# A change to a kernel

A Trainium2 kernel in raw Bass. Each change is traced through the code before it is run; then its result is given, and at the end why.

## The inputs

From the reference program:

~~~python
kernel_name = 'mk_gnn_ffn_d1_gnn_r8_e6b54f'
_drawn_inputs = setup_inputs
def setup_inputs(seed: int=0):
    np.random.seed(seed)
    _w = jnp.asarray
    def _rec_inputs():
        import jax
        import jax.numpy as jnp
        _gk = jax.random.key(seed)
        x = -0.0006008 + 1.001 * jax.random.normal(jax.random.fold_in(_gk, 1), (6250, 256), jnp.float32)
        src = jax.random.randint(jax.random.fold_in(_gk, 2), (100000,), 0, 6250, jnp.int32)
        dst = jax.random.randint(jax.random.fold_in(_gk, 3), (100000,), 0, 6250, jnp.int32)
        _o = jnp.argsort(dst, stable=True)
        src = src[_o]
        dst = dst[_o]
        return (x, src, dst)
    x, src, dst = _rec_inputs()
    def _L0_gnn_setup():
        import jax, jax.numpy as jnp
        import numpy as np
        N_NODES = 1250
        N_EDGES = 40000
        D_IN = 256
        D_OUT = 256
        key = jax.random.key(seed)
        k1, k2, k3, k4 = jax.random.split(key, 4)
        x = jax.random.normal(k1, (N_NODES, D_IN), dtype=jnp.float32)
        edge_index = jax.random.randint(k2, (2, N_EDGES), 0, N_NODES, dtype=jnp.int64)
        weight = jax.random.normal(k3, (2 * D_IN, D_OUT), dtype=jnp.float32) / np.sqrt(2 * D_IN)
        bias = jax.random.normal(k4, (D_OUT,), dtype=jnp.float32)
        return {'x': x, 'edge_index': edge_index, 'weight': weight, 'bias': bias}
    _L0_gnn_all = _L0_gnn_setup()
    _L0_gnn_in = {k: v for k, v in _L0_gnn_all.items() if k in ('weight', 'bias')}
    del _L0_gnn_all
    def _L0_ffn_setup():
        import math
        import jax, jax.numpy as jnp
        import numpy as np
        CAPACITY_FACTOR = 1.25
        key = jax.random.key(seed)
        ks = jax.random.split(key, 5)
        B, L, D, F, E = (8, 1024, 256, 1024, 8)
        h = jax.random.normal(ks[0], (B, L, D), dtype=jnp.float32)
        gate_w = jax.random.normal(ks[1], (D, E), dtype=jnp.float32) * 0.02
        gate_b = jnp.zeros((E,), dtype=jnp.float32)
        w1 = jax.random.normal(ks[2], (E, D, F), dtype=jnp.float32) * (1.0 / math.sqrt(D))
        b1 = jnp.zeros((E, F), dtype=jnp.float32)
        w2 = jax.random.normal(ks[3], (E, F, D), dtype=jnp.float32) * (1.0 / math.sqrt(F))
        b2 = jnp.zeros((E, D), dtype=jnp.float32)
        return {'h': h, 'gate_w': gate_w, 'gate_b': gate_b, 'w1': w1, 'b1': b1, 'w2': w2, 'b2': b2}
    _L0_ffn_all = _L0_ffn_setup()
    _L0_ffn_in = {k: v for k, v in _L0_ffn_all.items() if k in ('gate_w', 'gate_b', 'w1', 'b1', 'w2', 'b2')}
    del _L0_ffn_all
    return {'x': x, 'src': src, 'dst': dst, 'L0_gnn_weight': _L0_gnn_in['weight'], 'L0_gnn_bias': _L0_gnn_in['bias'], 'L0_ffn_gate_w': _L0_ffn_in['gate_w'], 'L0_ffn_gate_b': _L0_ffn_in['gate_b'], 'L0_ffn_w1': _L0_ffn_in['w1'], 'L0_ffn_b1': _L0_ffn_in['b1'], 'L0_ffn_w2': _L0_ffn_in['w2'], 'L0_ffn_b2': _L0_ffn_in['b2']}
def setup_inputs(seed=0):
    import zlib
    import numpy as np
    out = dict(_drawn_inputs(seed))
    spreads = {'L0_ffn_gate_b': (0.0, 0.1), 'L0_ffn_b1': (0.0, 0.8), 'L0_ffn_b2': (0.0, 0.8)}
    factors = {}
    for name, (base, spread) in spreads.items():
        noise = np.random.default_rng([zlib.crc32(name.encode()), seed]).standard_normal(out[name].shape)
        drawn = base * np.exp(spread * noise) if base else spread * noise
        out[name] = jnp.asarray(drawn.astype(out[name].dtype))
    for name, factor in factors.items():
        out[name] = (out[name] * factor).astype(out[name].dtype)
    return out
~~~

## The kernel

This version passes the check below. Parts that the changes do not touch are left out, as marked.

~~~python
import numpy as np
import concourse.bass as bass
from concourse import mybir
from contextlib import ExitStack
FP32 = mybir.dt.float32
BF16 = mybir.dt.bfloat16
I32 = mybir.dt.int32
I16 = mybir.dt.int16
ALU = mybir.AluOpType
ACT = mybir.ActivationFunctionType
AX = mybir.AxisListType.X
P = 128
N = 6250
D = 256
E_EDGES = 100000
NB = -(-N // P)
LAST = N - (NB - 1) * P
TQ = 4
QE = TQ * P
QH = 98
NQ = 2 * QH
QS = 4
FULLQ = E_EDGES // QE
TAIL = E_EDGES - FULLQ * QE
# ... lines 25 to 30 stand in the diff
JF = F // P
KD = D // P
CAP = -(-5 * N // (4 * EX))
CH = -(-CAP // P)
SLOTS = CH * P
ROW = 260
C_OFF, C_RSTD, C_GATE, C_NODE = D, D + 1, D + 2, D + 3
EPS = 1e-5
AW = D + 1
TRIPS = NQ // QS
C0 = EX
TABW = 2 * TRIPS + 6
NSLOTS = 2 * TRIPS + EX * CH + 6
RV = EX + 1
DISP_ROWS = EX * SLOTS + P
FAR = 1 << 20
def gnn_moe_layer(nc, x, src, dst, gnn_w, gnn_b, gate_w, gate_b, w1, b1, w2, b2, out):
    ds = bass.ds
    parts_d = nc.dram_tensor("parts_d", (N, NPART * D), BF16, kind="Internal").ap()
    disp_d = nc.dram_tensor("disp_d", (DISP_ROWS, ROW), FP32, kind="Internal").ap()
    ctx = ExitStack()
    with ctx:
        def sb(name, shape, dt):
            return ctx.enter_context(nc.sbuf_tensor(name, shape, dt))
        def pb(name, shape):
            return ctx.enter_context(nc.psum_tensor(name, shape, FP32))
        def sem(name):
            return ctx.enter_context(nc.semaphore(name))
        w1_sb = sb("w1_sb", [P, KD, EX * F], FP32)
        w2_sb = sb("w2_sb", [P, JF, EX * D], FP32)
        acc = sb("acc", [P, NB * AW], FP32)
        ring = sb("ring", [P, 2 * TQ, NPART * D], BF16)
# ... lines 63 to 71 left out
        block0 = sb("block0", [P, NB], FP32)
        node_id = sb("node_id", [P, NB], FP32)
        rev = sb("rev", [P, EX], FP32)
        rev9 = sb("rev9", [P, EX], FP32)
        off1 = sb("off1", [P, NB], FP32)
        rstd1 = sb("rstd1", [P, NB], FP32)
# ... lines 78 to 93 left out
        row = sb("row", [P, ROW], FP32)
# ... lines 95 to 100 left out
        xs = sb("xs", [P, ROW], FP32)
        ys = sb("ys", [P, ROW], FP32)
        b2_b = sb("b2_b", [P, D], FP32)
        hid = sb("hid", [P, F], FP32)
        hid_t = sb("hid_t", [P, JF, P], FP32)
        xc_t = hid_t[:, 0:KD, :]
        node_i = sb("node_i", [P, 1], I32)
        w1_flat = w1_sb[:, :, :].rearrange("p k f -> p (k f)")
        w2_flat = w2_sb[:, :, :].rearrange("p j f -> p (j f)")
# ... lines 110 to 116 stand in the diff
        at = NPART * XW
        dst_i = carve(w2_flat, at, 2 * QE).bitcast(I32)
        src_i = carve(w2_flat, at + 2 * QE, 2 * QE).bitcast(I32)
        dst_f = carve(w2_flat, at + 4 * QE, 2 * QE)
        src_f = carve(w2_flat, at + 6 * QE, 2 * QE)
        dst_m = carve(w2_flat, at + 8 * QE, 2 * QE)
        b1_r = w1_flat[0:EX * JF, 7 * XW:7 * XW + P]
        qmm = carve(w2_flat, at + 10 * QE, 4)
        qmi = carve(w2_flat, at + 10 * QE + 8, 4).bitcast(I32)
        qmf = carve(w2_flat, at + 10 * QE + 16, 4)
        bn1 = carve(w1_flat, 7 * XW + P, XG * 6)
        mv1 = carve(w1_flat, 7 * XW + P + 64, XG * 4)
        nt1 = carve(w1_flat, 7 * XW + P + 128, XG * 4)
        tabs = [carve(w2_flat, at + 10 * QE + 32 + i * 2 * TABW, 2 * TABW)[0:1, :] for i in range(4)]
        one_row = carve(w2_flat, at + 10 * QE + 32 + 8 * TABW, P)[0:1, :]
# ... lines 132 to 136 left out
        stage_clear = sem("stage_clear")
        stage_in = sem("stage_in")
        const_in = sem("const_in")
        b1_in = sem("b1_in")
        consts = sem("consts")
# ... lines 142 to 154 stand in the diff
        edges_t = sem("edges_t")
        edges_copied = sem("edges_copied")
        qblocks = sem("qblocks")
        qrow = sem("qrow")
        qtab_ready = sem("qtab_ready")
# ... lines 160 to 168 left out
        valid_ready = sem("valid_ready")
# ... lines 170 to 190 left out
        x1_out = sem("x1_out")
# ... lines 192 to 206 left out
        res_out = sem("res_out")
        block = ctx.enter_context(nc.Block())
        def chunks(t):
            return t - (C0 - 1)
        @block.sync
# ... lines 212 to 257 stand in the diff
            sp.wait_ge(edges_copied, 5)
            sp.sem_inc(sp_turn, 1)
            def load_weights(e, half):
                if half == 0:
                    for k in range(KD):
                        sp.dma_start(w1_sb[:, k, ds(e * F, F)],
                                     w1[ds(e, 1), k * P:(k + 1) * P, :].rearrange("e p f -> p (e f)")
                                     ).then_inc(weights_in, 16)
                else:
                    for j in range(0, JF, 4):
                        sp.dma_start(w2_sb[:, j:j + 4, ds(e * D, D)],
                                     w2[ds(e, 1), j * P:(j + 4) * P, :].rearrange("e (j p) f -> p (e j) f", p=P)
# ... lines 270 to 272 left out
            last, end, t_reg = (sp.alloc_register(n) for n in ("last_node_slot", "chunk_end", "slot"))
            def next_block(t, known):
                if known is None:
                    sp.load([blk2], ntab[0:1, ds(t, 1)])
                    return sp.snap(sp.snap(blk2, min_val=0, max_val=NB - 2) * P)
                return known * P
            def load_node(t, known=None, rows=P):
# ... lines 280 to 282 left out
                sp.dma_start(xb[0:rows, :], x[ds(b, rows), :]).then_inc(xb_in, 16)
            def load_xs(t):
                sp.sem_inc(sp_turn, 1)
                sp.load(code, ctab[0:1, ds(t, 1), :])
                sp.dma_start(xs[:, :], disp_d[ds(sp.snap(code[0], min_val=0, max_val=EX * SLOTS), P), :]
                             ).then_inc(xs_in, 16)
            def load_ys(t):
                sp.load(code, ctab[0:1, ds(t, 1), :])
                first = sp.snap(code[0], min_val=0, max_val=EX * SLOTS)
                e = sp.snap(code[1], min_val=0, max_val=EX - 1)
                if not isinstance(t, int):
                    sp.wait_ge(res_out, 16 * chunks(t))
                sp.dma_start(ys[:, :], disp_d[ds(first, P), :]).then_inc(ys_in, 16)
                sp.dma_start(b2_b[:, :], b2[ds(e, 1), :].to_broadcast((P, D))).then_inc(ys_in, 16)
# ... lines 297 to 302 stand in the diff
                        sp.load([blk], ntab[0:1, ds(t, 1)])
                    b = sp.snap(sp.snap(blk, min_val=0, max_val=NB - 2) * P) if known is None else known * P
                    sp.wait_ge(x1_ready, t + 1)
                    sp.dma_start(out[ds(b, rows), :], row[0:rows, 0:D]).then_inc(x1_out, 16)
                    if next_node:
# ... lines 308 to 310 left out
                if chunk:
                    sp.wait_ge(code_ready, chunks(t))
                    sp.wait_ge(xc_ready, chunks(t))
                    if prev:
                        sp.sem_inc(sp_turn, 1)
                        sp.wait_ge(disp_out, 16 * t)
                        sp.wait_ge(x1_out, 16 * t)
                    load_xs(t + 1)
                    load_ys(t)
            sp.wait_ge(qtab_ready, 2)
            sp.wait_ge(x1_out, 16)
            sp.sem_inc(sp_turn, 1)
# ... lines 323 to 328 stand in the diff
                trip(t)
            sp.load([last], ends[0:1, 0:1])
            sp.reg_mov(t_reg, TRIPS)
            with sp.While(lambda: sp.snap(t_reg) + 1 < sp.snap(last)):
                trip(sp.snap(t_reg, min_val=TRIPS, max_val=TABW - 4))
                sp.reg_add(t_reg, t_reg, 1)
            trip(sp.snap(t_reg, min_val=TRIPS, max_val=TABW - 4), next_known=NB - 1, next_rows=LAST)
            sp.reg_add(t_reg, t_reg, 1)
            trip(sp.snap(t_reg, min_val=TRIPS, max_val=TABW - 3), known=NB - 1, rows=LAST, next_node=False)
# ... lines 338 to 341 left out
            sp.wait_ge(x1_out, 16 * sp.snap(t_reg))
            sp.wait_ge(ends_ready, 1)
            sp.sem_inc(sp_turn, 1)
            sp.load([end], ends[0:1, 1:2])
            with sp.While(lambda: sp.snap(t_reg) < sp.snap(end)):
                trip(sp.snap(t_reg, min_val=TRIPS, max_val=NSLOTS - 3), node=False, prev=False)
                sp.reg_add(t_reg, t_reg, 1)
            sp.wait_ge(ys_in, 32 * (sp.snap(t_reg) - C0 + 1))
            sp.wait_ge(xs_in, 16 * (sp.snap(t_reg) - C0 + 1))
            sp.sem_inc(sp_turn, 1)
# ... lines 352 to 358 stand in the diff
            pool.memset(seen[:, :], 0.0)
            pool.memset(taken[:, :], 0.0)
            pool.memset(one_row[:, :], 1.0)
            pool.memset(ctab[:, :, 0:1], EX * SLOTS)
            pool.memset(ctab[:, :, 1:2], EX - 1)
# ... lines 364 to 371 stand in the diff
            pool.iota(block0[:, :], [[P, NB]], base=0, channel_multiplier=0, allow_small_or_imprecise_dtypes=True)
            pool.iota(node_id[:, :], [[P, NB]], base=0, channel_multiplier=1, allow_small_or_imprecise_dtypes=True)
            pool.iota(rev[:, :], [[-1, EX]], base=EX, channel_multiplier=0, allow_small_or_imprecise_dtypes=True)
            pool.iota(rev9[:, :], [[-1, EX]], base=EX + RV, channel_multiplier=0,
# ... lines 376 to 379 left out
            pool.affine_select(out=ident[:, :], in_=ident[:, :], compare_op=ALU.not_equal, fill=1.0,
                               base=0, pattern=[[-1, P]], channel_multiplier=1)
            pool.affine_select(out=tri[:, :], in_=tri[:, :], compare_op=ALU.is_ge, fill=0.0,
                               base=0, pattern=[[1, P]], channel_multiplier=-1).then_inc(consts, 1)
            for view, dram in ((gb_sb[:, :], gnn_b.rearrange("(a n) -> a n", a=1).to_broadcast((P, D))),
                               (gateb_sb[:, :], gate_b.rearrange("(a n) -> a n", a=1).to_broadcast((P, EX))),
# ... lines 386 to 391 stand in the diff
                pool.memset(acc[:, g * AC:(g + 1) * AC], 0.0)
                pool.wait_ge(r1_ready, g + 1)
                if g >= 2:
                    pool.wait_ge(parts_out[s], 16 * (g // 2))
                pool.tensor_tensor(
                    out=parts[s][:, :].rearrange("p (b k d) -> p b k d", k=NPART, d=D)[:, :, 2, :],
                    in0=r1[s][:, :].rearrange("p (b d) -> p b d", d=D),
                    in1=r1[s][:, :].bitcast(BF16).rearrange("p (b d t) -> p b d t", d=D, t=2)[:, :, :, 1],
                    op=ALU.subtract).then_inc(low_done, 1)
            pool.wait_ge(parts_out[0], 16 * (NG // 2 + 2))
            pool.wait_ge(parts_out[1], 16 * (NG // 2))
            last, end, t_reg = (pool.alloc_register(n) for n in ("last_node_slot", "chunk_end", "slot"))
            def gather(t, k, j):
# ... lines 405 to 407 left out
                free = pool.snap((t * QS + k) * TQ + j + 1)
                pool.wait_ge(ring_free, free)
                pool.sem_inc(pool_turn, 1)
                pool.indirect_dma_start(
# ... lines 412 to 419 stand in the diff
                    disp_d[:, :], bass.IndirectOffsetOnAxis(ap=slot[0:rows, 0:1], axis=0), row[0:rows, :], None,
                    bounds_check=EX * SLOTS - 1, oob_is_err=False).then_inc(disp_out, 16)
            def results(t):
                pool.wait_ge(res_ready, chunks(t))
                pool.sem_inc(pool_turn, 1)
                pool.indirect_dma_start(
                    out[:, :], bass.IndirectOffsetOnAxis(ap=node_i[:, 0:1], axis=0), ys[:, 0:D], None,
                    bounds_check=N - 1, oob_is_err=False).then_inc(res_out, 16)
            def trip(t, quads=True, prev=True, chunk=True, rows=P):
                for k in range(QS):
                    for j in range(TQ):
# ... lines 431 to 437 stand in the diff
                trip(t, chunk=False)
            with pool.Fori(C0, TRIPS) as t:
                trip(t)
            pool.load([last], ends[0:1, 0:1])
            pool.reg_mov(t_reg, TRIPS)
            with pool.While(lambda: pool.snap(t_reg) < pool.snap(last) + 1):
                trip(pool.snap(t_reg), quads=False)
                pool.reg_add(t_reg, t_reg, 1)
            trip(pool.snap(t_reg), quads=False, rows=LAST)
            pool.reg_add(t_reg, t_reg, 1)
            pool.wait_ge(ends_ready, 1)
            pool.sem_inc(pool_turn, 1)
# ... lines 450 to 454 left out
            pool.wait_ge(res_out, 16 * (pool.snap(t_reg) - C0 + 1))
        @block.scalar
        def _(act):
            def rsqrt_start(to, of, tmp):
                act.activation(tmp, of, ACT.Ln)
                act.drain()
# ... lines 461 to 484 stand in the diff
                            act.activation(to[:, h * QH:(h + 1) * QH, :].rearrange("p q j -> p j q"),
# ... lines 486 to 491 stand in the diff
            def prepare_node(t, known=None):
                act.wait_ge(xb_in, 16 * (t + 1))
                act.wait_ge(deg_ready, t + 1)
                act.activation(cat[:, 0:D], xb[:, :], ACT.Identity, scale=rstd1[:, ds(known, 1)],
                               bias=off1[:, ds(known, 1)])
                act.activation(cat[:, D:2 * D], acc[:, ds(known * AW, D)], ACT.Identity, scale=sm[:, 21:22]
                               ).then_inc(cat_ready, 1)
            def trip(t, node=True, prev=True, chunk=True, known=None):
                c = chunks(t)
                if node and known is None:
                    act.load([blk], ntab[0:1, ds(t, 1)])
                    known = act.snap(blk, min_val=0, max_val=NB - 2)
                if prev:
                    act.wait_ge(xl_ps, t + 1)
                    act.activation(cat_t[:, 0:KD, :], ps_a[:, 0:KD, :], ACT.Copy).then_inc(xlt_ready, 1)
                if node:
                    prepare_node(t, known)
                if chunk:
                    act.wait_ge(xs_in, 16 * c)
                    act.activation(hid[:, 0:D], xs[:, 0:D], ACT.Identity, scale=xs[:, C_RSTD:C_RSTD + 1],
                                   bias=xs[:, C_OFF:C_OFF + 1]).then_inc(xc_ready, 1)
                    act.load(code, ctab[0:1, ds(t, 1), :])
                    e = act.snap(code[1], min_val=0, max_val=EX - 1)
                if node:
                    act.wait_ge(cat_ps, t + 1)
                    act.activation(cat_t[:, :, :], ps_a[:, :, :], ACT.Copy).then_inc(catt_ready, 1)
                if chunk:
                    act.wait_ge(xc_ps, c)
                    act.activation(xc_t, ps_t[:, 0:KD, :], ACT.Copy).then_inc(xct_ready, 1)
                if prev:
                    act.wait_ge(logit_ready, t + 1)
                    act.activation(g8[:, 1, :], g8[:, 0, :], ACT.Exp, bias=sm[:, 16:17],
                                   accum_out=sm[:, 17:18]).then_inc(exp_ready, 1)
                if node:
# ... lines 526 to 529 left out
                    rsqrt_start(sm[:, 2:3], sm[:, 0:1], sm[:, 1:2]).then_inc(norm_ready, 1)
                if chunk:
                    for h in range(2):
                        act.wait_ge(hid_ps, 2 * c - 1 + h)
                        act.activation(hid[:, h * 512:(h + 1) * 512], ps_h[:, h * 512:(h + 1) * 512],
                                       ACT.Copy).then_inc(hid_ready, 1)
                if chunk:
                    for h in range(2):
                        act.wait_ge(hidt_ps, 2 * c - 1 + h)
                        for j in range(h * 4, h * 4 + 4):
                            done = act.activation(hid_t[:, j, :], ps_t[:, j, :], ACT.Relu,
                                                  bias=b1_t[:, ds(e * JF + j, 1)])
                        done.then_inc(hidt_ready, 1)
                if node:
                    act.wait_ge(var2_ready, t + 1)
                    rsqrt_start(sm[:, 12:13], sm[:, 10:11], sm[:, 11:12]).then_inc(ln2_ready, 1)
                if node:
                    act.wait_ge(stat2_ready, t + 1)
                    act.activation(cat[:, D:2 * D], row[:, 0:D], ACT.Identity, scale=row[:, C_RSTD:C_RSTD + 1],
                                   bias=row[:, C_OFF:C_OFF + 1]).then_inc(xl_ready, 1)
            with act.Fori(0, C0) as t:
                trip(t, chunk=False)
            with act.Fori(C0, TRIPS) as t:
                trip(t)
            act.load([last], ends[0:1, 0:1])
            act.reg_mov(t_reg, TRIPS)
            with act.While(lambda: act.snap(t_reg) < act.snap(last)):
                trip(act.snap(t_reg, min_val=0, max_val=TABW - 3))
                act.reg_add(t_reg, t_reg, 1)
            trip(act.snap(t_reg, min_val=0, max_val=TABW - 2), known=NB - 1)
# ... lines 560 to 568 left out
        def _(pe):
            pe.sem_inc(ring_free, 2 * TQ)
            pe.sem_inc(xl_ps, 1)
            pe.sem_inc(y_ready, 1)
            pe.sem_inc(visit_done, 2)
            pe.wait_ge(consts, 1)
            pe.wait_ge(stage_f, 1)
            for m, staged in enumerate((dst_f, src_f)):
                for h in range(2):
                    if m or h:
                        pe.wait_ge(edges_copied, 2 * m + h)
                    for j in range(TQ):
                        last = pe.transpose(ps_a[:, j, 0:QH], staged[0:QH, h * QE + j * P:h * QE + (j + 1) * P],
                                            ident[0:QH, 0:QH])
                    last.then_inc(edges_t, 1)
            pe.wait_ge(b1_in, 16)
            pe.wait_ge(edges_copied, 4)
            pe.transpose(ps_a[:, 0, 0:EX * JF], b1_r, ident[0:EX * JF, 0:EX * JF]).then_inc(edges_t, 1)
            pe.wait_ge(qblocks, 1)
            for m in range(4):
                last = pe.matmul(ps_b[0:1, m * QH:(m + 1) * QH], qmf[0:QH, m:m + 1], ident[0:QH, 0:QH],
                                 start=True, stop=True)
            last.then_inc(qrow, 1)
# ... lines 592 to 600 left out
            last, end, t_reg = (pe.alloc_register(m) for m in ("last_node_slot", "chunk_end", "slot"))
            pe.wait_ge(qtab_ready, 2)
            def visit(t, k, s, final, between=()):
                ps = ps_q[s]
                for j in range(TQ):
                    pe.wait_ge(gathered[(k % 2) * TQ + j], 16 * (2 * t + k // 2 + 1))
                    for part in range(NPART):
                        mm = pe.matmul(ps[:, 0:D], sel[:, s, j, :],
# ... lines 609 to 611 left out
                    if final:
                        mm.then_inc(ring_free, 1)
                    mm = pe.matmul(ps[:, D:AW], sel[:, s, j, :], ones_bf[:, :], start=False,
                                   stop=(j == TQ - 1), skip_group_check=True)
                    if j == TQ - 1:
                        mm.then_inc(visit_done, 1)
# ... lines 618 to 631 left out
            def trip(t, quads=True, node=True, prev=True, chunk=True, rows=P):
# ... lines 633 to 673 left out
                def down(js):
                    for j in js:
# ... lines 676 to 681 left out
                        last_ = pe.matmul(ps_b[:, 0:D], hid_t[:, j, :], w2_sb[:, j, ds(expert[0] * D, D)],
# ... lines 683 to 696 left out
                def counts():
                    pe.wait_ge(hot_ready, t + 1)
                    if chunk:
                        pe.wait_ge(y_read, c)
                    pe.matmul(ps_b[:, D:D + EX], tri[0:rows, :], hot[0:rows, :], start=True, stop=True)
                    pe.matmul(ps_b[:, D + EX:D + 2 * EX], ones[0:rows, :], hot[0:rows, :],
# ... lines 703 to 709 left out
                plan = [[steps((prev, gate), (chunk, load_expert)),
                         steps(),
                         steps((node, cat_transposes), (chunk, xc_transposes)),
                         steps()],
                        [steps((node, linear, 0)),
                         steps((node, linear, 1)),
                         steps((chunk, up, 0)),
                         steps()],
                        [steps((prev, counts), (chunk, up, 1), (quads, load_quads)),
                         steps((chunk, hid_transposes, 0)),
                         steps((chunk, hid_transposes, 1)),
                         steps((chunk, down, (0, 1)))],
                        [steps((chunk, down, (2, 3))),
                         steps((chunk, down, (4, 5))),
                         steps((chunk, down, (6, 7))),
# ... lines 725 to 732 left out
            with pe.Fori(0, C0) as t:
                trip(t, chunk=False)
            pe.wait_ge(weights_in, 16 * EX * (KD + JF // 4))
            with pe.Fori(C0, TRIPS) as t:
                trip(t)
            pe.load([last], ends[0:1, 0:1])
            pe.reg_mov(t_reg, TRIPS)
            with pe.While(lambda: pe.snap(t_reg) < pe.snap(last) + 1):
                trip(pe.snap(t_reg, min_val=0, max_val=TABW - 2), quads=False)
                pe.reg_add(t_reg, t_reg, 1)
            trip(pe.snap(t_reg, min_val=0, max_val=TABW - 1), quads=False, node=False, rows=LAST)
# ... lines 744 to 750 left out
        def _(dve):
            def newton(to, v, r, tmp):
                dve.tensor_tensor(tmp, v, r, ALU.mult)
                dve.drain()
                dve.tensor_tensor(tmp, tmp, r, ALU.mult)
                dve.drain()
                dve.tensor_scalar(tmp, tmp, -0.5, 1.5, ALU.mult, ALU.add)
                dve.drain()
                return dve.tensor_tensor(to, tmp, r, ALU.mult)
            def half_newton(v, r, to):
                dve.scalar_tensor_tensor(out=to, in0=v, scalar=r, in1=r, op0=ALU.mult, op1=ALU.mult)
                dve.drain()
                return dve.tensor_scalar(to, to, -0.5, 1.5, ALU.mult, ALU.add)
            dve.sem_inc(acc_done, 1)
            def edge_lists():
# ... lines 766 to 775 stand in the diff
                dve.tensor_reduce(qmm[0:QH, 0:2], dst_f[0:QH, :].rearrange("p (h e) -> p h e", h=2), AX, ALU.min)
                dve.tensor_reduce(qmm[0:QH, 2:4], dst_m[0:QH, :].rearrange("p (h e) -> p h e", h=2), AX, ALU.max)
                dve.drain()
                dve.tensor_copy(qmi[0:QH, :], qmm[0:QH, :])
                dve.drain()
# ... lines 781 to 786 stand in the diff
                                ps_b[0:1, 0:4 * QH].rearrange("o (m q) -> o m q", m=2)).then_inc(qtab_ready, 1)
            def slot_tables():
                count, ta, tb, tc = tabs
                dve.memset(ta[:, :], float(NB))
                dve.drain()
                dve.tensor_reduce(ta[:, 0:TRIPS], ps_b[0:1, 0:NQ].rearrange("o (u k) -> o u k", k=QS), AX, ALU.min)
                dve.drain()
                cur, other = ta, tb
                step = 1
                while step < TRIPS:
                    dve.tensor_tensor(other[:, 0:TABW - step], cur[:, 0:TABW - step], cur[:, step:TABW],
                                      ALU.min)
                    dve.tensor_copy(other[:, TABW - step:TABW], cur[:, TABW - step:TABW])
                    dve.drain()
                    cur, other = other, cur
                    step *= 2
                dve.memset(tc[:, 0:2], 0.0)
                dve.tensor_copy(tc[:, 2:TABW], cur[:, 1:TABW - 1])
                dve.drain()
                dve.tensor_tensor(ta[:, 0:TABW], tc[:, 0:TABW], count[:, 0:TABW], ALU.subtract)
                dve.drain()
                cur, other = ta, tb
                step = 1
                while step < TABW:
                    dve.tensor_tensor(other[:, step:TABW], cur[:, step:TABW], cur[:, 0:TABW - step], ALU.min)
                    dve.tensor_copy(other[:, 0:step], cur[:, 0:step])
                    dve.drain()
                    cur, other = other, cur
                    step *= 2
                dve.memset(other[:, 0:1], 0.0)
                dve.tensor_tensor(other[:, 1:TABW], cur[:, 0:TABW - 1], count[:, 0:TABW - 1], ALU.add)
                dve.drain()
                dve.tensor_copy(ntab[:, :], other[:, 0:TABW])
                dve.tensor_scalar(last_f[:, :], other[:, TRIPS + 1:TRIPS + 2], -1.0, float(TRIPS + NB), ALU.mult, ALU.add)
                dve.tensor_tensor(tc[:, 0:TABW - 1], other[:, 1:TABW], other[:, 0:TABW - 1], ALU.subtract)
                dve.memset(tc[:, TABW - 1:TABW], 0.0)
                dve.drain().then_inc(vrow, 1)
                dve.tensor_copy(ends[:, 0:1], last_f[:, :]).then_inc(qtab_ready, 1)
                dve.wait_ge(valid_ps, 1)
                dve.memset(valid[:, 0:1], 0.0)
                dve.tensor_copy(valid[:, 1:TABW], ps_b[:, 0:TABW - 1])
                dve.drain().then_inc(valid_ready, 1)
# ... lines 829 to 838 stand in the diff
                for b in range(XG):
                    dve.bn_aggr(mv1[:, o + 2 * b:o + 2 * b + 2], bn1[:, b * 6:(b + 1) * 6])
# ... lines 841 to 876 stand in the diff
                dve.tensor_copy(idx[:, k * TQ:(k + 1) * TQ], src_t[:, ds(q, 1), :]).then_inc(idx_ready, 1)
            def select(q, s, b):
                dve.scalar_tensor_tensor(
                    out=sel[:, s, :, :], in0=lane[:, :].rearrange("p (j m) -> p j m", j=1).to_broadcast((P, TQ, P)),
                    scalar=block0[:, ds(b, 1)],
                    in1=dst_t[:, ds(q, 1), :].rearrange("p q j -> p (q j)").rearrange("p (j m) -> p j m", m=1)
                    .to_broadcast((P, TQ, P)),
                    op0=ALU.add, op1=ALU.is_equal).then_inc(sel_ready, 1)
            def add(s, b):
                to = acc[:, ds(b * AW, AW)]
# ... lines 887 to 889 left out
            pending = dve.alloc_register("pending_block")
            regs = [dve.alloc_register(f"quad_blocks{i}") for i in range(2 * QS)]
            next_regs = [dve.alloc_register(f"next_quad_blocks{i}") for i in range(2 * QS)]
            dve.reg_mov(n, 0)
# ... lines 894 to 899 stand in the diff
            def select_quad(t, k):
                dve.reg_mov(b, regs[2 * k])
                with dve.While(lambda: dve.snap(b) < dve.snap(regs[2 * k + 1])):
                    to = dve.snap(b, min_val=0, max_val=NB - 1)
# ... lines 904 to 907 left out
                    add((k + 1) % 2, dve.snap(pending, min_val=0, max_val=NB - 1))
# ... lines 909 to 911 left out
                to = dve.snap(b, min_val=0, max_val=NB - 1)
# ... lines 913 to 916 left out
            def add_last(t, k):
                dve.wait_ge(visit_done, dve.snap(n) + 2)
                add((k + 1) % 2, dve.snap(pending, min_val=0, max_val=NB - 1))
# ... lines 920 to 922 left out
            def block_of(t, known):
                if known is None:
                    dve.load([blk], ntab[0:1, ds(t, 1)])
                    return dve.snap(blk, min_val=0, max_val=NB - 2)
                return known
            def prepare_node(t, known=None):
                c = block_of(t, known)
                dve.tensor_copy(sm[:, 26:27], node_id[:, ds(c, 1)])
                dve.tensor_scalar(sm[:, 21:22], acc[:, ds(c * AW + D, 1)], 1.0, None, ALU.max)
# ... lines 932 to 943 left out
            def finish_row(t):
                def s0():
                    dve.wait_ge(count_ps, t + 1)
                    dve.tensor_tensor(g8[:, 6, :], ps_b[:, D:D + EX], seen[:, :], ALU.add)
                    dve.tensor_scalar(sm[:, 24:25], sm[:, 19:20], float(-SLOTS), float((EX + RV) * SLOTS - 1),
                                      ALU.mult, ALU.add)
                def s1():
                    dve.tensor_tensor(g8[:, 6, :], g8[:, 6, :], hot[:, :], ALU.mult)
# ... lines 952 to 954 left out
                def s3():
                    dve.tensor_scalar(sm[:, 23:24], sm[:, 22:23], float(CAP), float(EX * SLOTS), ALU.is_gt, ALU.mult)
# ... lines 957 to 960 left out
            def new_row(t):
# ... lines 962 to 964 left out
                dve.tensor_tensor(sm[:, 4:5], sm[:, 3:4], sm[:, 2:3], ALU.mult)
                dve.drain()
                dve.wait_ge(x1_out, 16 * (t + 1))
                dve.wait_ge(disp_out, 16 * (t + 1))
                dve.scalar_tensor_tensor(out=row[:, 0:D], in0=ps_a[:, 0:KD, :].rearrange("p k d -> p (k d)"), scalar=sm[:, 4:5], in1=xb[:, :],
                                         op0=ALU.mult, op1=ALU.add)
                dve.tensor_copy(row[:, C_NODE:C_NODE + 1], sm[:, 26:27])
                dve.drain().then_inc(xb_free, 1)
                dve.tensor_tensor(row[:, 0:D], row[:, 0:D], gb_sb[:, :], ALU.add).then_inc(x1_ready, 1)
                dve.drain()
                dve.bn_stats(bn[:, :], row[:, 0:D])
# ... lines 976 to 979 left out
            def normalise_row(t):
                dve.wait_ge(ln2_ready, t + 1)
                half_newton(sm[:, 10:11], sm[:, 12:13], sm[:, 13:14])
                dve.tensor_scalar(sm[:, 14:15], sm[:, 8:9], sm[:, 12:13], -1.0, ALU.mult, ALU.mult)
# ... lines 984 to 1010 left out
            def choose(t, whole=True):
# ... lines 1012 to 1036 left out
                def s8():
                    dve.sem_inc(code_ready, 1)
                return [s0, s1, s2, s3, s4, s5, s6, s7, s8]
            def result(t, node):
# ... lines 1041 to 1062 left out
                def s7():
                    dve.sem_inc(res_ready, 1)
# ... lines 1065 to 1154 left out
~~~

## The check

Each version is built for the chip and then run in the instruction-level simulator with its race detector on. The run must end, and the outputs must be finite and agree with the reference within bounds. A version can fail by a data race, a semaphore race, a deadlock, NaN or inf, wrong values, a read of memory that it has not written, or a refusal by the build. The simulator fills memory that was never written with NaN and refuses most reads of bytes that still belong to an earlier tile.

## Change 1, to the kernel above

~~~diff
--- before.py
+++ after.py
@@ -25,6 +25,7 @@
 PAD_DST = 16383
 NPART = 3
 XG = 7
+XA = 5
 NG = NB // XG
 EX = 8
 F = 1024
@@ -110,7 +111,10 @@
         def carve(flat, at, n):
             return flat[:, at:at + n]
         XW = XG * D
-        xin = [carve(w1_flat, s * XW, XW) for s in (0, 1, 6)]
+        ring_flat = ring[:, :, :].rearrange("p k d -> p (k d)").bitcast(FP32)
+        xin = [carve(w1_flat, s * XW, XW) for s in (0, 1, 6, 8)]
+        xin += [carve(w2_flat, w2_flat.shape[1] - (s + 1) * XW, XW) for s in range(2)]
+        xin += [carve(ring_flat, 0, XW)]
         xn = [carve(w1_flat, (2 + s) * XW, XW) for s in range(2)]
         r1 = [carve(w1_flat, (4 + s) * XW, XW) for s in range(2)]
         parts = [carve(w2_flat, s * NPART * XW // 2, NPART * XW // 2).bitcast(BF16) for s in range(2)]
@@ -142,13 +146,16 @@
         pool_step = sem("pool_step")
         pool_turn = sem("pool_turn")
         sp_turn = sem("sp_turn")
-        xin_in = [sem(f"xin_in{s}") for s in range(3)]
-        xin_used = sem("xin_used")
+        xin_in = [sem(f"xin_in{g}") for g in range(NG)]
         var1_ready = sem("var1_ready")
         ln1_ready = sem("ln1_ready")
-        xn_ready = sem("xn_ready")
+        rstd_ready = sem("rstd_ready")
+        xn_dve = sem("xn_dve")
+        xn_act = sem("xn_act")
         r1_ready = sem("r1_ready")
         hi_copied = sem("hi_copied")
+        mid_copied = sem("mid_copied")
+        fill_out = sem("fill_out")
         low_done = sem("low_done")
         parts_out = [sem(f"parts_out{s}") for s in range(2)]
         stage_f = sem("stage_f")
@@ -212,46 +219,42 @@
         def _(sp):
             def load_x(g):
                 blocks = XG if g < NG - 1 else XG - 1
-                sp.dma_start(xin[g % 3][:, 0:blocks * D].rearrange("p (b d) -> p b d", d=D),
+                sp.dma_start(xin[g][:, 0:blocks * D].rearrange("p (b d) -> p b d", d=D),
                              x[ds(g * (XG * P), blocks * P), :].rearrange("(b p) d -> p b d", p=P)
-                             ).then_inc(xin_in[g % 3], 16)
+                             ).then_inc(xin_in[g], 16)
                 if g == NG - 1:
-                    sp.dma_start(xin[g % 3][0:LAST, (XG - 1) * D:XG * D], x[(NB - 1) * P:N, :]
-                                 ).then_inc(xin_in[g % 3], 16)
+                    sp.dma_start(xin[g][0:LAST, (XG - 1) * D:XG * D], x[(NB - 1) * P:N, :]
+                                 ).then_inc(xin_in[g], 16)
             def store_parts(g, s, blocks):
                 sp.dma_start(parts_d[ds(g * (XG * P), blocks * P), :].rearrange("(b p) d -> p b d", p=P),
                              parts[s][:, 0:blocks * NPART * D].rearrange("p (b d) -> p b d", d=NPART * D)
                              ).then_inc(parts_out[s], 16)
             load_x(0)
-            load_x(1)
             sp.wait_ge(stage_clear, 1)
             for dram, staged in ((dst, dst_i), (src, src_i)):
                 sp.dma_start(staged[0:QH, 0:QE],
                              dram[0:QH * QE].rearrange("(p e) -> p e", e=QE)).then_inc(stage_in, 16)
                 sp.dma_start(staged[0:FULLQ - QH, QE:2 * QE],
                              dram[QH * QE:FULLQ * QE].rearrange("(p e) -> p e", e=QE)).then_inc(stage_in, 16)
-                sp.dma_start(staged[FULLQ - QH:FULLQ - QH + 1, QE:QE + TAIL],
-                             dram[FULLQ * QE:E_EDGES].rearrange("(p e) -> p e", p=1)).then_inc(stage_in, 16)
-            sp.dma_start(b1_r, b1.rearrange("e (j p) -> (e j) p", p=P)).then_inc(b1_in, 16)
-            load_x(2)
+            for g in range(1, NG):
+                load_x(g)
+            def fill_block(i):
+                sp.dma_start(disp_d[0:EX * SLOTS, :].rearrange("(e i p) c -> i p e c", p=P, i=CH)[ds(i, 1), :, :, :]
+                             .rearrange("i p e c -> p (i e) c"),
+                             ys[:, :].rearrange("p (a c) -> p a c", a=1).to_broadcast((P, EX, ROW))
+                             ).then_inc(fill_out, 16)
             for g in range(NG):
                 s = g % 2
-                if g + 3 < NG:
-                    sp.wait_ge(xin_used, g + 1)
-                    load_x(g + 3)
                 sp.wait_ge(low_done, g + 1)
-                sp.wait_ge(hi_copied, g + 1)
+                sp.wait_ge(mid_copied, g + 1)
                 if g < NG - 1:
                     store_parts(g, s, XG)
                 else:
                     store_parts(g, s, XG - 1)
                     sp.dma_start(parts_d[(NB - 1) * P:N, :],
                                  parts[s][0:LAST, (XG - 1) * NPART * D:XG * NPART * D]).then_inc(parts_out[s], 16)
-                if g == 0:
-                    sp.wait_ge(consts, 1)
-                    sp.dma_start(disp_d.rearrange("(t p) c -> p t c", p=P),
-                                 row[:, :].rearrange("p (a c) -> p a c", a=1).to_broadcast((P, DISP_ROWS // P, ROW))
-                                 ).then_inc(x1_out, 16)
+            sp.wait_ge(consts, 1)
+            sp.dma_start(disp_d[EX * SLOTS:DISP_ROWS, :], ys[:, :]).then_inc(x1_out, 16)
             sp.wait_ge(parts_out[0], 16 * (NG // 2 + 2))
             sp.wait_ge(parts_out[1], 16 * (NG // 2))
             sp.wait_ge(valid_ready, 1)
@@ -297,6 +300,7 @@
             def trip(t, node=True, chunk=True, known=None, rows=P, next_known=None, next_rows=P, next_node=True,
                      weights=False, prev=True):
                 if weights:
+                    fill_block(t)
                     load_weights(t, 0)
                 if node:
                     if known is None:
@@ -323,6 +327,7 @@
             load_node(0)
             with sp.Fori(0, C0) as t:
                 trip(t, chunk=False, weights=True)
+            sp.wait_ge(fill_out, 16 * C0)
             load_xs(C0)
             load_ys(C0 - 1)
             with sp.Fori(C0, TRIPS) as t:
@@ -352,7 +357,12 @@
         @block.gpsimd
         def _(pool):
             pool.memset(dst_i[:, :], PAD_DST)
-            pool.memset(src_i[:, :], 0).then_inc(stage_clear, 1)
+            pool.memset(src_i[:, :], 0)
+            pool.memset(xin[NG - 1][:, (XG - 1) * D:XG * D], 0.0).then_inc(stage_clear, 1)
+            for dram, staged in ((dst, dst_i), (src, src_i)):
+                pool.dma_start(staged[FULLQ - QH:FULLQ - QH + 1, QE:QE + TAIL],
+                               dram[FULLQ * QE:E_EDGES].rearrange("(p e) -> p e", p=1)).then_inc(stage_in, 16)
+            pool.dma_start(b1_r, b1.rearrange("e (j p) -> (e j) p", p=P)).then_inc(b1_in, 16)
             pool.memset(ident[:, :], 0.0)
             pool.memset(tri[:, :], 1.0)
             pool.memset(ones[:, :], 1.0)
@@ -364,8 +374,9 @@
             pool.memset(hot[:, :], 0.0)
             pool.memset(sm[:, :], 0.0)
             pool.memset(node_i[:, :], FAR)
-            pool.memset(row[:, 0:C_NODE], 0.0)
-            pool.memset(row[:, C_NODE:C_NODE + 1], float(FAR))
+            pool.memset(row[:, :], 0.0)
+            pool.memset(ys[:, 0:C_NODE], 0.0)
+            pool.memset(ys[:, C_NODE:C_NODE + 1], float(FAR))
             pool.memset(xb[:, :], 0.0)
             pool.memset(ones_bf[:, :], 1.0).then_inc(pool_step, 1)
             pool.iota(lane[:, :], [[1, P]], base=0, channel_multiplier=0, allow_small_or_imprecise_dtypes=True)
@@ -386,6 +397,9 @@
                                (gw_sb[:, :, :], gnn_w.rearrange("(k p) n -> p k n", p=P)),
                                (gatew_sb[:, :, :], gate_w.rearrange("(k p) n -> p k n", p=P))):
                 pool.dma_start(view, dram).then_inc(const_in, 16)
+            pool.wait_ge(stage_in, 16 * 6)
+            pool.tensor_copy(dst_f[0:QH, :], dst_i[0:QH, :])
+            pool.tensor_copy(src_f[0:QH, :], src_i[0:QH, :]).then_inc(stage_f, 1)
             AC = NB * AW // NG
             for g in range(NG):
                 s = g % 2
@@ -412,8 +426,12 @@
                     ring[:, (k % 2) * TQ + j, :], None, parts_d[:, :],
                     bass.IndirectOffsetOnAxis(ap=idx[:, k * TQ + j:k * TQ + j + 1], axis=0)
                 ).then_inc(gathered[(k % 2) * TQ + j], 16)
-            def dispatch(t, rows=P):
+            def dispatch(t, rows=P, fill=False):
                 pool.wait_ge(x1_out, 16)
+                if fill:
+                    pool.sem_inc(pool_turn, 1)
+                    pool.wait_ge(fill_out, 16 * (t + 1))
+                    pool.sem_inc(pool_turn, 1)
                 pool.wait_ge(row_ready, t + 1)
                 pool.sem_inc(pool_turn, 1)
                 pool.indirect_dma_start(
@@ -431,7 +449,7 @@
                         if quads:
                             gather(t, k, j)
                 if prev:
-                    dispatch(t, rows)
+                    dispatch(t, rows, fill=not chunk)
                 if chunk:
                     results(t)
             with pool.Fori(0, C0) as t:
@@ -461,24 +479,39 @@
                 return act.activation(to, tmp, ACT.Exp, scale=-0.5)
             act.preload_act_table_set("natural_log_exp_and_others")
             act.wait_ge(consts, 1)
+            def rstd_start(g):
+                o = (g % 2) * 2 * XG
+                act.wait_ge(var1_ready, g + 1)
+                rsqrt_start(nt1[:, o + XG:o + 2 * XG], mv1[:, o + 1:o + 2 * XG:2], nt1[:, o:o + XG]
+                            ).then_inc(ln1_ready, 1)
+            def parts_view(g):
+                return parts[g % 2][:, :].rearrange("p (b k d) -> p b k d", k=NPART, d=D)
+            def top_half(f32):
+                return f32[:, :].bitcast(BF16).rearrange("p (b d t) -> p b d t", d=D, t=2)[:, :, :, 1]
+            def mid_copy(g):
+                act.wait_ge(r1_ready, g + 1)
+                act.activation(parts_view(g)[:, :, 1, :], top_half(r1[g % 2]), ACT.Copy).then_inc(mid_copied, 1)
+            rstd_start(0)
             for g in range(NG):
                 s = g % 2
-                act.wait_ge(var1_ready, g + 1)
-                o = (g % 2) * 2 * XG
-                rsqrt_start(nt1[:, o + XG:o + 2 * XG], mv1[:, o + 1:o + 2 * XG:2], nt1[:, o:o + XG]
-                            ).then_inc(ln1_ready, 1)
-                view = parts[s][:, :].rearrange("p (b k d) -> p b k d", k=NPART, d=D)
-                act.wait_ge(xn_ready, g + 1)
+                if g + 1 < NG:
+                    rstd_start(g + 1)
+                act.wait_ge(rstd_ready, g + 1)
+                if g >= 2:
+                    act.wait_ge(r1_ready, g - 1)
+                for b in range(XA):
+                    c = g * XG + b
+                    last = act.activation(xn[s][:, b * D:(b + 1) * D], xin[g][:, b * D:(b + 1) * D], ACT.Identity,
+                                          scale=rstd1[:, c:c + 1], bias=off1[:, c:c + 1])
+                last.then_inc(xn_act, 1)
+                act.drain()
+                act.wait_ge(xn_dve, g + 1)
                 if g >= 2:
                     act.wait_ge(parts_out[s], 16 * (g // 2))
-                act.activation(view[:, :, 0, :],
-                               xn[s][:, :].bitcast(BF16).rearrange("p (b d t) -> p b d t", d=D, t=2)[:, :, :, 1],
-                               ACT.Copy)
-                act.wait_ge(r1_ready, g + 1)
-                act.activation(view[:, :, 1, :],
-                               r1[s][:, :].bitcast(BF16).rearrange("p (b d t) -> p b d t", d=D, t=2)[:, :, :, 1],
-                               ACT.Copy).then_inc(hi_copied, 1)
-                if g == 1:
+                act.activation(parts_view(g)[:, :, 0, :], top_half(xn[s]), ACT.Copy).then_inc(hi_copied, 1)
+                if g:
+                    mid_copy(g - 1)
+                if g == 2:
                     for m, to in enumerate((dst_t, src_t)):
                         for h in range(2):
                             act.wait_ge(edges_t, 2 * m + h + 1)
@@ -486,6 +519,8 @@
                                            ps_a[:, :, 0:QH], ACT.Copy).then_inc(edges_copied, 1)
                     act.wait_ge(edges_t, 5)
                     act.activation(b1_t[:, :], ps_a[:, 0, 0:EX * JF], ACT.Copy).then_inc(edges_copied, 1)
+            mid_copy(NG - 1)
+            act.wait_ge(qtab_ready, 2)
             blk = act.alloc_register("node_block")
             code = [act.alloc_register(n) for n in ("chunk_row", "chunk_expert")]
             last, end, t_reg = (act.alloc_register(n) for n in ("last_node_slot", "chunk_end", "slot"))
@@ -766,10 +801,7 @@
                 dve.memset(src_t[:, NQ:NQ + 3, :], 0)
                 dve.memset(dst_t[:, NQ:NQ + 3, :], PAD_DST)
                 dve.memset(ps_q[1][:, 0:AW], 0.0)
-                dve.wait_ge(stage_in, 16 * 6)
-                dve.tensor_copy(dst_f[0:QH, :], dst_i[0:QH, :])
-                dve.tensor_copy(src_f[0:QH, :], src_i[0:QH, :]).then_inc(stage_f, 1)
-                dve.drain()
+                dve.wait_ge(stage_f, 1)
                 dve.scalar_tensor_tensor(out=dst_m[0:QH, :], in0=dst_f[0:QH, :], scalar=float(N), in1=dst_f[0:QH, :],
                                          op0=ALU.is_lt, op1=ALU.mult)
                 dve.drain()
@@ -781,6 +813,7 @@
                 dve.tensor_scalar(qmi[0:QH, :], qmi[0:QH, :], 7, None, ALU.logical_shift_right)
                 dve.drain()
                 dve.tensor_copy(qmf[0:QH, :], qmi[0:QH, :]).then_inc(qblocks, 1)
+            def quad_table():
                 dve.wait_ge(qrow, 1)
                 dve.memset(qtab[0:1, NQ:NQ + QS, :], 0)
                 dve.tensor_copy(qtab[0:1, 0:NQ, :].rearrange("o q m -> o m q"),
@@ -829,10 +862,9 @@
                 dve.memset(ps_b[:, 0:D], 0.0)
                 dve.memset(ps_a[:, :, :], 0.0)
             def stats(g):
-                s = g % 2
-                dve.wait_ge(xin_in[g % 3], 16 * (g // 3 + (1 if g < NG - 1 else 2)))
-                x_g = xin[g % 3][:, :].rearrange("p (b d) -> p b d", d=D)
-                o = s * 2 * XG
+                o = (g % 2) * 2 * XG
+                dve.wait_ge(xin_in[g], 16 * (1 if g < NG - 1 else 2))
+                x_g = xin[g][:, :].rearrange("p (b d) -> p b d", d=D)
                 for b in range(XG):
                     dve.bn_stats(bn1[:, b * 6:(b + 1) * 6], x_g[:, b, :])
                 dve.drain()
@@ -841,36 +873,47 @@
                 dve.drain()
                 dve.tensor_scalar(mv1[:, o + 1:o + 2 * XG:2], mv1[:, o + 1:o + 2 * XG:2], EPS, None,
                                   ALU.add).then_inc(var1_ready, 1)
-            stats(0)
-            for g in range(NG):
+            def rstds(g):
                 s = g % 2
                 o = s * 2 * XG
-                xn_g = xn[s][:, :].rearrange("p (b d) -> p b d", d=D)
-                x_g = xin[g % 3][:, :].rearrange("p (b d) -> p b d", d=D)
-                if g + 1 < NG:
-                    stats(g + 1)
                 dve.wait_ge(ln1_ready, g + 1)
                 newton(rstd1[:, g * XG:(g + 1) * XG], mv1[:, o + 1:o + 2 * XG:2], nt1[:, o + XG:o + 2 * XG],
                        nt1[:, o:o + XG])
                 dve.drain()
+                dve.scalar_tensor_tensor(out=off1[:, g * XG:(g + 1) * XG], in0=mv1[:, o:o + 2 * XG:2], scalar=-1.0,
+                                         in1=rstd1[:, g * XG:(g + 1) * XG], op0=ALU.mult, op1=ALU.mult
+                                         ).then_inc(rstd_ready, 1)
                 if g >= 2:
                     dve.wait_ge(hi_copied, g - 1)
+                for b in range(XA, XG):
+                    c = g * XG + b
+                    mm = dve.tensor_scalar(xn[s][:, b * D:(b + 1) * D], xin[g][:, b * D:(b + 1) * D],
+                                           mv1[:, o + 2 * b:o + 2 * b + 1], rstd1[:, c:c + 1],
+                                           ALU.subtract, ALU.mult)
+                mm.then_inc(xn_dve, 1)
+                dve.drain()
+            def rest(g):
+                s = g % 2
+                dve.wait_ge(xn_act, g + 1)
+                if g >= 2:
+                    dve.wait_ge(mid_copied, g - 1)
                     dve.wait_ge(low_done, g - 1)
-                for b in range(XG):
-                    c = g * XG + b
-                    mm = dve.tensor_scalar(xn_g[:, b, :], x_g[:, b, :], mv1[:, o + 2 * b:o + 2 * b + 1], rstd1[:, c:c + 1],
-                                           ALU.subtract, ALU.mult)
-                mm.then_inc(xn_ready, 1)
-                dve.scalar_tensor_tensor(out=off1[:, g * XG:(g + 1) * XG], in0=mv1[:, o:o + 2 * XG:2], scalar=-1.0,
-                                         in1=rstd1[:, g * XG:(g + 1) * XG], op0=ALU.mult, op1=ALU.mult)
-                dve.drain().then_inc(xin_used, 1)
                 dve.tensor_tensor(r1[s][:, :], xn[s][:, :],
                                   xn[s][:, :].bitcast(BF16).rearrange("p (d t) -> p d t", t=2)[:, :, 1],
                                   ALU.subtract).then_inc(r1_ready, 1)
+            stats(0)
+            stats(1)
+            for g in range(NG):
+                rstds(g)
+                if g:
+                    rest(g - 1)
+                if g + 2 < NG:
+                    stats(g + 2)
                 if g == 1:
                     edge_lists()
-                if g == 2:
-                    slot_tables()
+                if g == 4:
+                    quad_table()
+            rest(NG - 1)
             dve.wait_ge(consts, 1)
             dve.wait_ge(edges_copied, 5)
             def quad_rows(q, k):
@@ -894,6 +937,7 @@
             dve.reg_mov(pending, 0)
             for q in range(3):
                 quad_rows(q, q)
+            slot_tables()
             dve.drain()
             blk = dve.alloc_register("node_block")
             last, end, t_reg = (dve.alloc_register(m) for m in ("last_node_slot", "chunk_end", "slot"))
~~~

### Trace

1. The diff, in order.
 - `XA = 5`; `xin` grows to seven buffers in `w1_flat`, `w2_flat` and `ring`.
 - Semaphores: one `xin_in` per group; `xin_used` and `xn_ready` go; `rstd_ready`, `xn_dve`, `xn_act`, `mid_copied`, `fill_out` arrive.
 - SP: loads have no reuse waits; `parts` stores wait on `mid_copied`; the `disp_d` fill comes from `ys`, in eight `fill_block(i)` plus a tail.
 - Pool: zeroes the last block of `xin[6]`, issues two tail loads and `b1_r`, converts `dst_f`/`src_f`, and `dispatch` waits on `fill_out`.
 - ACT: normalises five blocks per group, `mid_copy` lags by one group, the edge copies move to g == 2, and `act.wait_ge(qtab_ready, 2)` is added.
 - DVE: `rstds`/`rest` split; `quad_table` at g == 4; `slot_tables()` moves from g == 2 to after the prologue.

2. Do the buffers overlap? XW = 1792. In `w1_flat` (16384 words) xin uses 0..3583, 10752..12543 and 14336..16127; xn/r1 use 3584..10751; b1_r/bn1/mv1/nt1 end at 12828. In `w2_flat`, parts end at 5376, staging and tables at 10496 + 32 + 832 + 128 = 11488, and the new xin start at 12800. The ring view has 3072 words. All are disjoint.

3. Is `xin[6]` fully written? Pool zeroes columns 1536..1791 before `stage_clear`; SP issues `load_x(6)` after that wait, with two increments, and `stats(6)` waits for 32. Rows 106..127 therefore hold zeros. The ring's first gather follows Pool's final `parts_out` waits, which lie behind every read of xin. Closed.

4. Is the staging complete? `stage_in` gets four increments from SP and two from Pool, 96 in all. Pool waits for 96, copies, and increments `stage_f`; DVE and PE both wait for it. Closed.

5. Normalisation, g = 0. ACT waits `var1_ready` 1 and 2; DVE gives both before `rstds(0)`. `rstd_ready` 1 follows the rstd1 drain and rides on the off1 write. ACT writes blocks 0..4, DVE 5..6; ACT drains, waits `xn_dve` 1, and copies the top half.
 Middle, g = 3: ACT waits `r1_ready` 2, so `rest(1)` has read xn[1]; DVE waits `hi_copied` 2. `rest(3)` waits `xn_act` 4, `mid_copied` 2 and `low_done` 2, so r1[1] is free.
 Last, g = 6: `rest(6)` follows the loop and `mid_copy(6)` ends ACT's loop. `mid_copied` 7 comes after hi(6) on the ACT FIFO. The counts agree.

6. Can this cycle hang? At g, hi(g) needs parts[s] from g-2, whose store needs mid(g-2), done in ACT iteration g-1, after `rest(g-2)` in DVE iteration g-1. `quad_table` needs `qrow`, which needs edge copies from ACT iteration 2, before DVE iteration 4 needs them. No cycle appears.

7. mv1 and nt1: `stats(g+2)` reuses slot g % 2 after `rstds(g)` has drained and ACT's read has been answered by `ln1_ready`. Closed.

8. The fill: CAP = 977, CH = 8, SLOTS = 1024. `fill_block(i)` covers rows e*1024 + 128i + p for i = 0..7. Dispatch t has at most 128t earlier nodes, so its slots lie within fills 0..t. `load_ys(7)` overwrites ys only after `fill_out` reaches 128. One point is less tidy: Pool waits for 16(t+1) on a semaphore that a later fill also increments. The Trainium skill (DMA: Bandwidth & Descriptors) warns that two DMAs in flight on one semaphore can meet such a count early. Pool's `pool_turn` increments are printed, but no printed line waits for them, so this stays open.

9. What did the old place of `slot_tables()` order? Its end, in the printed lines, is `dve.drain().then_inc(valid_ready, 1)`, then `dve.memset(ps_b[:, 0:D], 0.0)` and `dve.memset(ps_a[:, :, :], 0.0)`. In the old code these ran at g == 2, before the xn work of g = 3, whose `xn_ready` ACT waited for. So ACT's trips came after the ps_a memset. Now nothing of the normalisation follows it.

10. What does ACT wait for instead? `act.wait_ge(qtab_ready, 2)`. The second increment sits on `dve.tensor_copy(ends[:, 0:1], last_f[:, :]).then_inc(qtab_ready, 1)`. After it DVE still waits for `valid_ps`, writes `valid`, drains, and only then memsets ps_b and ps_a. The wait covers ntab and ends, but not ps_a.

11. Does another wait order ACT's first ps_a read? Trip t = 0 has node and prev true. ACT loads ntab, runs `act.wait_ge(xl_ps, t + 1)`, that is 1, and then reads `ps_a[:, 0:KD, :]` into cat_t. The 1 is supplied by `pe.sem_inc(xl_ps, 1)` at the head of PE's program, before any work. `deg_ready` is waited for only later, in `prepare_node`. No printed semaphore lies between the DVE memset and this read.

12. Timing: ACT needs one register load, while DVE has a PE round trip and several writes to do. ACT can read first, seeing transposes in columns 0..97 and columns no printed write has filled, hence a read of memory that it has not written; or it overlaps the memset in the same bank. The Trainium skill (PSUM) says ScalarE and VectorE in one bank × quadrant together raise a collision.

13. Weighing: the ps_a pair, ACT's trip 0 read against DVE's memset at the end of `slot_tables`, is unordered on every schedule. The unwritten read is a consequence of one order. The `fill_out` count is only possible, and later. A data race is the forecast.

Verdict before the run: it fails with a data race (chance of passing: 7 in 100).

### Result

The version failed with a data race.

~~~text
RaceCondition: Single-core race (core 0)
WRITE(w2_sb) without proper synchronization with prior op WRITE(w2_sb) which is Pool instruction #5, but this WRITE is only synchronized with Pool instructions through #4. The current op is SDMA packets on SWDGE queue 0 (qPoolDynamic) engines 0,1,2,3,4,5,6,7,8,9,10,11,12,13,14,15 (#0 on engine 0).
Prior Instruction I-648 :  PL Memset out=[dt.int32@w2_sb_set+5376:[[16384, 128], [1, 1024]]] mode=Const constant=16383 
Current Instruction I-651 :  PL DMACopy out=[dt.int32@w2_sb_set+1595136:[[16384, 1], [10, 16], [1, 10]]] in=[dt.int32@in_dst_set+99840:[[10, 16], [1, 1], [1, 10]]] queue=qPoolDynamic mode=Copy oob_is_err=True cce_op=AluOpType.bypass single_packet=False ant_dge_precooked=False  update:S[stage_in]+=16
~~~

## Trying a fix

The message sets Pool's DMA of the 160 tail entries of `dst` into `staged[FULLQ - QH:FULLQ - QH + 1, ...]` (I-651) against Pool's own `pool.memset(dst_i[:, :], PAD_DST)` (I-648, instruction #5), and finds the DMA ordered only through #4. Change 1 moved the tail loads from SP, behind `sp.wait_ge(stage_clear, 1)`, onto Pool with no wait. The detector does not take issuing a DMA to await earlier memsets; the `src` tail has the same gap. One wait for `stage_clear` covers both. The repair also mends the `ps_a` fault of trace steps 9 to 13: the second `qtab_ready` increment precedes DVE's memset of `ps_a`, so a third on that memset, awaited by ACT, is needed. PE keeps 2, and its `valid_ps` increment, which likely stands in left-out lines, must not wait for that memset.

~~~diff
--- before.py
+++ after.py
@@ -360,4 +360,5 @@
             pool.memset(src_i[:, :], 0)
             pool.memset(xin[NG - 1][:, (XG - 1) * D:XG * D], 0.0).then_inc(stage_clear, 1)
+            pool.wait_ge(stage_clear, 1)
             for dram, staged in ((dst, dst_i), (src, src_i)):
                 pool.dma_start(staged[FULLQ - QH:FULLQ - QH + 1, QE:QE + TAIL],
@@ -521,5 +522,5 @@
                     act.activation(b1_t[:, :], ps_a[:, 0, 0:EX * JF], ACT.Copy).then_inc(edges_copied, 1)
             mid_copy(NG - 1)
-            act.wait_ge(qtab_ready, 2)
+            act.wait_ge(qtab_ready, 3)
             blk = act.alloc_register("node_block")
             code = [act.alloc_register(n) for n in ("chunk_row", "chunk_expert")]
@@ -861,5 +862,5 @@
                 dve.drain().then_inc(valid_ready, 1)
                 dve.memset(ps_b[:, 0:D], 0.0)
-                dve.memset(ps_a[:, :, :], 0.0)
+                dve.memset(ps_a[:, :, :], 0.0).then_inc(qtab_ready, 1)
             def stats(g):
                 o = (g % 2) * 2 * XG
~~~

Pool's wait is met by its own third memset, so both tail loads follow all staging memsets. The third `qtab_ready` increment comes after the two that SP and PE count, behind a DVE drain, so their waits stay sound. ACT's trip 0 then follows the `ps_a` memset. `fill_out` looks ordered: SP reaches the next fill through `x1_ready`, behind `disp_out` of the current dispatch. The remaining risk is a fault in left-out lines that the early stop hid; passing is likelier than not. Chance of passing: 66 in 100.

The patched version stopped with an error in the simulator.

~~~text
RuntimeError: Attempt to update semaphore #101 stage_in in software dma but it must start at 0 and instead its value is 16
~~~

### A second try, on top of the first

The first fault is gone: the run passes the race over `dst_i` and stops at one that it hid. The message says that a software DMA updates `stage_in` while its value is 16, where it must start at 0. Change 1 issues the two tail loads from Pool, whose DMAs are software-generated, yet keeps `stage_in`, which SP's four loads also increment. One SP load had landed first. The Trainium skill (DMA: Bandwidth & Descriptors) likewise asks for a dedicated semaphore that is 0 at first DMA use. A repair has to give Pool's two loads their own semaphore, with Pool waiting for 4 loads on `stage_in` and 2 on the new one. That keeps the loads on Pool. In the printed lines `b1_in`, `const_in`, `disp_out` and `res_out` receive no SP DMA.

~~~diff
--- before.py
+++ after.py
@@ -141,4 +141,5 @@
         stage_clear = sem("stage_clear")
         stage_in = sem("stage_in")
+        stage_tail = sem("stage_tail")
         const_in = sem("const_in")
         b1_in = sem("b1_in")
@@ -363,5 +364,5 @@
             for dram, staged in ((dst, dst_i), (src, src_i)):
                 pool.dma_start(staged[FULLQ - QH:FULLQ - QH + 1, QE:QE + TAIL],
-                               dram[FULLQ * QE:E_EDGES].rearrange("(p e) -> p e", p=1)).then_inc(stage_in, 16)
+                               dram[FULLQ * QE:E_EDGES].rearrange("(p e) -> p e", p=1)).then_inc(stage_tail, 16)
             pool.dma_start(b1_r, b1.rearrange("e (j p) -> (e j) p", p=P)).then_inc(b1_in, 16)
             pool.memset(ident[:, :], 0.0)
@@ -399,5 +400,6 @@
                                (gatew_sb[:, :, :], gate_w.rearrange("(k p) n -> p k n", p=P))):
                 pool.dma_start(view, dram).then_inc(const_in, 16)
-            pool.wait_ge(stage_in, 16 * 6)
+            pool.wait_ge(stage_in, 16 * 4)
+            pool.wait_ge(stage_tail, 16 * 2)
             pool.tensor_copy(dst_f[0:QH, :], dst_i[0:QH, :])
             pool.tensor_copy(src_f[0:QH, :], src_i[0:QH, :]).then_inc(stage_f, 1)
~~~

SP's four loads give `stage_in` 64 and Pool's two give `stage_tail` 32, so both waits are met exactly and the conversion still follows all six loads. `stage_tail` starts at 0 and only Pool's DMAs raise it. One more semaphore is used, which fits beside number 101. The stop came early in the run, so the `ps_a` repair, the `fill_out` order and left-out lines are still untested; that keeps the chance moderate. Chance of passing: 66 in 100.

The patched version passed the check.

The run confirms that both earlier stops are gone (the patched version was not run on a chip). The patch cures them and keeps the tail loads on Pool. The tail loads, `b1_r` and Pool's later work now also wait for the `xin[6]` memset. A semaphore of their own was not the only repair, as the second try has it: with the two tail loads back on SP, as before the change, neither message would arise, but that part of the change would be undone. That PE's `valid_ps` increment stands in left-out lines was a guess. No run tested the `ps_a` hunk alone, so its need is read from the printed code and not shown by a run.

## Why change 1 failed

Two rules decide the case. The race detector does not take a DMA that Pool issues as held until Pool's earlier compute instructions have completed, although both stand on one engine; where they touch the same bytes, a wait or an explicit drain that covers their completion must come before it. The race report applies this. Before the change, SP issued the tail loads after `sp.wait_ge(stage_clear, 1)`. In the patch Pool waits for its third memset, and since each of its cores runs its shares in order, that wait also covers the first two.

A semaphore that a software DMA updates must start at 0 at the first such update; the second message states this. Before the change SP issued all six staging loads, and none of them was a software DMA.

Whether a chip is exposed to the first fault is not shown; a late memset there would replace tail destinations with `PAD_DST` and lose edges. No run shows such values.

The trace in hindsight. The verdict named the right kind of failure but not the cause that the run reported: the trace settled on `ps_a` in steps 9 to 13, and the run stopped earlier. Step 4 is false where it ends "Closed.": its 96 counts arrivals, orders no memset before Pool's loads, and mixes SP's and Pool's DMAs on one semaphore.

The `ps_a` fault is consistent with the printed code: the increment that ends ACT's `qtab_ready` wait precedes DVE's memset, and `xl_ps` is given in advance. In the patched version ACT waits for an increment on the memset itself. The unwritten read in step 12 is a guess.

The `fill_out` doubt in step 8 is settled by printed lines. SP issues fill t+1 after `sp.wait_ge(x1_ready, t + 1)`. DVE gives that count after waiting for `disp_out` at 16(t+1), which dispatch t raises after its own `fill_out` wait. The later increment is ordered after the wait, so it cannot meet the count early. Step 8 is therefore wrong to leave the point open, and step 13 to call it possible.

To carry over. When an engine issues a DMA onto bytes that the same engine wrote earlier, as after a move to the engine that clears the destination, check that a wait or an explicit drain before the DMA covers the completion of that write, directly or through a later instruction; program order alone does not. Counting the DMA's own increments does not test that order. When the DMA becomes a software one, check also that its completion semaphore is still 0 when it first updates it.
